# A change to a kernel

A Trainium2 kernel in raw Bass. Each change is traced through the code before it is run; then its result is given, and at the end why.

## The inputs

From the reference program:

~~~python
kernel_name = 'mk_decoder_postln_d2_seqx_r4_3348e7'
~~~

The reference program's inputs, by name, type and shape:

~~~text
x: float32 [1, 2048, 256]
ctx_1024: float32 [1, 1601, 256]
mask_BxS2_bf1: bool [1, 1601]
L0_attn_w_qkv: float32 [768, 256]
L0_attn_b_qkv: float32 [768]
L0_attn_w_out: float32 [256, 256]
L0_attn_b_out: float32 [256]
L0_xattn_wq_w: float32 [256, 256]
L0_xattn_wq_b: float32 [256]
L0_xattn_wk_w: float32 [256, 256]
L0_xattn_wk_b: float32 [256]
L0_xattn_wv_w: float32 [256, 256]
L0_xattn_wv_b: float32 [256]
L0_xattn_wo_w: float32 [256, 256]
L0_xattn_wo_b: float32 [256]
L0_ffn_norm_scale: float32 [256]
L0_ffn_gate_w: float32 [256, 8]
L0_ffn_gate_b: float32 [8]
L0_ffn_mlp1_w: float32 [8, 256, 1024]
L0_ffn_mlp1_b: float32 [8, 1024]
L0_ffn_mlp2_w: float32 [8, 512, 256]
L0_ffn_mlp2_b: float32 [8, 256]
L1_attn_Wq: float32 [256, 256]
L1_attn_bq: float32 [256]
L1_attn_Wk: float32 [256, 256]
L1_attn_bk: float32 [256]
L1_attn_Wv: float32 [256, 256]
L1_attn_bv: float32 [256]
L1_attn_Wo: float32 [256, 256]
L1_attn_bo: float32 [256]
L1_xattn_ln_gamma: float32 [256]
L1_xattn_ln_beta: float32 [256]
L1_xattn_w_q: float32 [256, 1024]
L1_xattn_w_kv: float32 [256, 2048]
L1_xattn_w_out: float32 [1024, 256]
L1_xattn_b_out: float32 [256]
L1_xattn_gate: float32 [1]
L1_ffn_weight: float8_e4m3fn [256, 256]
L1_ffn_weight_scale: float32 []
L1_ffn_bias: float32 [256]
~~~

## The kernel

This version passes the check below. Parts that the changes do not touch are left out, as marked.

~~~python
from contextlib import ExitStack
import concourse.bass as bass
from concourse import mybir
ALU = mybir.AluOpType
ACT = mybir.ActivationFunctionType
AX = mybir.AxisListType
F32 = mybir.dt.float32
BF16 = mybir.dt.bfloat16
I32 = mybir.dt.int32
U32 = mybir.dt.uint32
U8 = mybir.dt.uint8
RMAX = bass.bass_isa.ReduceOp.max
P = 128
D = 256
KC = D // P
S = 2048
NCTX = 1601
QT = S // P
# ... lines 19 to 22 left out
TOPK = 64
NEG = -1.0e18
SPLITS = ((0, 0), (0, 1), (0, 2), (1, 0), (1, 1), (2, 0))
STACK = DH * len(SPLITS)
MASK_ROW = STACK
SHIFT_ROW = STACK + 1
ROWS = STACK + 4
STEEP = 1.0e20
SLOTS = 4
# ... lines 32 to 34 left out
class Scope:
# ... lines 36 to 42 left out
    def sem(self, name):
        self.sems.append(self.nc.alloc_semaphore(f"{self.tag}_{name}"))
        return self.sems[-1]
# ... lines 46 to 49 left out
def load_inputs(nc, G, A):
    with ExitStack() as stack:
# ... lines 52 to 55 left out
        loaded, turns, evacs, ready = s.sem("loaded"), s.sem("turns"), s.sem("evacs"), s.sem("ready")
# ... lines 57 to 65 left out
        block = stack.enter_context(nc.Block())
# ... lines 67 to 80 left out
        def _(pe):
            pe.wait_ge(loaded, 5 * 16)
            for j, (srcs, _, _, _) in enumerate(jobs):
                if j >= 2:
                    pe.wait_ge(evacs, j - 1)
                at = 0
                for src, n in srcs:
                    mm = nc.tensor.transpose(turned[j % 2][:, at:at + n], src, G.ident[0:n, 0:n])
                    at += n
                mm.then_inc(turns, 1)
        @block.scalar
        def _(act):
            for j, (srcs, dst, c, at) in enumerate(jobs):
                act.wait_ge(turns, j + 1)
                n = sum(k for _, k in srcs)
                nc.scalar.activation(dst[:, c, at:at + n], turned[j % 2][:, 0:n], ACT.Copy).then_inc(evacs, 1)
# ... lines 97 to 101 left out
def project(nc, G, A, tag, srcT, nk, wq, wk, wv, bq, bk, bv, rope, mask, V):
    kt = tiles_of(nk)
    with ExitStack() as stack:
# ... lines 105 to 120 left out
        loaded, turned, w_ready = s.sem("loaded"), s.sem("turned"), s.sem("w_ready")
        formed, taken, v_formed, v_taken, split, rest_done, stored, masked, v_clear = (
            s.sem(x) for x in ("formed", "taken", "v_formed", "v_taken", "split", "rest_done",
                               "stored0", "masked", "v_clear"))
        stored = [stored, s.sem("stored1")]
        roped, r_chain = s.sem("roped"), s.sem("r_chain")
        n_loads = 6 + (16 if rope else 0) + (1 if mask is not None else 0)
        units = [(w, oc) for w in range(2) for oc in range(KC)]
        chunks = [tiles_of(S, CH) if w == 0 else tiles_of(nk, CH) for w, _ in units]
# ... lines 130 to 135 left out
        block = stack.enter_context(nc.Block())
        @block.sync
        def _(sp):
# ... lines 139 to 145 left out
            if mask is not None:
                sp.dma_start(maskb[:, 0:nk], mask.bitcast(U8)).then_inc(loaded, 16)
            for u, (w, oc) in enumerate(units):
                n = S if w == 0 else nk
# ... lines 150 to 200 left out
        def _(act):
# ... lines 202 to 216 left out
            for u, (w, oc) in enumerate(units):
                n = S if w == 0 else nk
                if not rope:
                    if u >= 2:
                        act.wait_ge(rest_done, 2 * (u - 1))
                    for c, (a, m) in enumerate(chunks[u]):
                        at = (ends[u - 1] if u else 0) + c
                        act.wait_ge(formed, at + 1)
                        nc.scalar.activation(full[:, u % 2, a:a + m], banks[at % 4][:, 0:m], ACT.Copy,
# ... lines 226 to 243 left out
        def _(dve):
            if rope:
                dve.wait_ge(loaded, n_loads * 16)
            for u, (w, oc) in enumerate(units):
                n = S if w == 0 else nk
                if rope:
                    scale = 0.25 if w == 0 else 1.0
                    for c, (a, m) in enumerate(chunks[u]):
                        at = (ends[u - 1] if u else 0) + c
                        dve.wait_ge(formed, at + 1)
                        if at:
                            dve.wait_ge(roped, at)
                        nc.vector.scalar_tensor_tensor(out=part[:, 0, 0:m], in0=banks[(2 * at) % 4][:, 0:m],
                                                       scalar=scale, in1=cos[:, a:a + m], op0=ALU.mult,
                                                       op1=ALU.mult).then_inc(r_chain, 1)
                        nc.vector.scalar_tensor_tensor(out=part[:, 1, 0:m], in0=banks[(2 * at + 1) % 4][:, 0:m],
                                                       scalar=scale, in1=sin[:, a:a + m], op0=ALU.mult,
                                                       op1=ALU.mult).then_inc(taken, 1)
                        dve.wait_ge(r_chain, at + 1)
                        dve.wait_ge(taken, at + 1)
                        nc.vector.tensor_tensor(full[:, u % 2, a:a + m], part[:, 0, 0:m], part[:, 1, 0:m],
                                                ALU.add).then_inc(roped, 1)
                dve.wait_ge(split, 3 * u + 1)
                if rope:
                    dve.wait_ge(roped, ends[u])
                nc.vector.tensor_tensor(rest[:, 0:n], full[:, u % 2, 0:n], parts[:, u % 2, 0, 0:n],
                                        ALU.subtract).then_inc(rest_done, 1)
                dve.wait_ge(split, 3 * u + 2)
                nc.vector.tensor_tensor(rest[:, 0:n], rest[:, 0:n], parts[:, u % 2, 1, 0:n],
                                        ALU.subtract).then_inc(rest_done, 1)
            dve.wait_ge(v_clear, 4)
            if mask is not None:
                dve.wait_ge(loaded, n_loads * 16)
                nc.vector.tensor_scalar(maskf[:, 0:nk], maskb[:, 0:nk], 1.0, -NEG, ALU.subtract,
                                        ALU.mult).then_inc(masked, 1)
                dve.wait_ge(masked, 1)
            nc.vector.tensor_copy(G.mask_row[:], maskf[:]).then_inc(masked, 1)
def load_head(nc, G, eng, h, nk, Kb, Qm, Qt, sem):
    slot = h & (SLOTS - 1)
    count = 0
    for j, (qp, kp) in enumerate(SPLITS):
        rows = slice(j * DH, (j + 1) * DH)
        eng.dma_start(Kb[rows, bass.ds(slot * S, nk)], G.k_parts[kp, bass.ds(h * DH, DH), 0:nk]).then_inc(sem, 16)
        count += 1
        for Q in (Qm, Qt):
            if Q is not None:
                eng.dma_start(Q[rows, bass.ds(slot * S, S)], G.q_parts[qp, bass.ds(h * DH, DH), :]).then_inc(sem, 16)
                count += 1
    return count
def attend_top(nc, G, tag, nk, V):
    kt = tiles_of(nk)
    NKT = len(kt)
    key_chunks = tiles_of(nk, CH)
    NSEG = 64
    seg_w = nk // NSEG
# ... lines 299 to 307 stand in the diff
    with ExitStack() as stack:
        s = Scope(nc, stack, tag)
        Kb = s.sb("k_stack", [ROWS, SLOTS * S], BF16)
        Qm = s.sb("q_stack_max", [ROWS, SLOTS * S], BF16)
        Qt = s.sb("q_stack_cut", [ROWS, SLOTS * S], BF16)
        score = s.sb("score", [P, 4, nk])
        cands = [s.sb(f"cand{b}", [P, 8 * NSEG]) for b in range(4)]
        tops = [s.sb(f"top{b}", [P, TOPK]) for b in range(4)]
        top_full = s.sb("top_full", [P, TOPK])
        slack, slack_full = s.sb("slack", [P, 4]), s.sb("slack_full", [P, 1])
        flag = s.sb("flag", [P, 4, NFLAG])
        flag_row, anyflag = s.sb("flag_row", [1, NFLAG]), s.sb("anyflag", [1, 4])
        shift = s.sb("shift", [P, 4, 2])
        stat = s.sb("stat", [P, 2, QT])
        stat_head = s.sb("stat_head", [P, 2, QT])
        statT = s.sb("statT", [2 * QT, P])
        stat_rest = s.sb("stat_rest", [2 * QT, P])
        stat_parts = s.sb("stat_parts", [2 * QT, 3, P], BF16)
        minus = s.sb("minus", [P, P], BF16)
        drop = s.sb("drop", [P, 2, CH], BF16)
        prob = s.sb("prob", [P, 2, QC, CH])
        Vh = s.sb("v_head", [P, 2, 2 * DH])
        O_out = s.sb("o_out", [P, CH])
        sA = [s.ps(f"by_query{b}", [P, CH]) for b in range(2)]
        yP = [s.ps(f"less_max{b}", [P, CH]) for b in range(2)]
        xP = [s.ps(f"less_cut_ps{b}", [P, CH]) for b in range(2)]
        O = s.ps("o_sum", [P, CH])
        turned = s.ps("turned", [P, CH])
# ... lines 336 to 350 stand in the diff
            for sem, n in events:
                eng.wait_ge(sem, n)
            if eng in (nc.vector, nc.gpsimd, nc.sync):
                eng.sem_inc(passed, 1)
        def heads(eng, search, products, settle, turn, b_start, b_end):
            def head(ha, hb, before):
                for u in range(LAG):
                    if ha is not None:
                        search(ha, 0, u)
                    if before is not None and u < TAIL:
                        products(before, QT - LAG + u, (QT - LAG + u) % 2)
                    settle(hb + 1, 0, u)
                if before is not None:
                    b_end(before)
                turn(hb)
                b_start(hb)
                if ha is not None:
                    search(ha, 0, LAG)
                products(hb, 0, 0)
                if ha is not None:
                    settle(ha, 0, LAG)
                with eng.Fori(1, G4) as g:
                    for u in range(4):
                        if ha is not None:
                            search(ha, g, u)
                        products(hb, 4 * g + (u - LAG), (u - LAG) % 2)
                        if ha is not None:
                            settle(ha, g, u)
                if not TAIL:
                    b_end(hb)
            for u in range(4):
                search(0, 0, u)
                if u == LAG:
                    settle(0, 0, u)
            with eng.Fori(1, G4) as g:
                for u in range(4):
                    search(0, g, u)
                    settle(0, g, u)
            if TAIL:
                head(1, 0, None)
                with eng.Fori(1, H - 1) as h:
                    head(h + 1, h, h - 1)
                head(None, H - 1, H - 2)
                for j in range(QT - LAG, NKT):
                    products(H - 1, j, j % 2)
                b_end(H - 1)
            else:
                with eng.Fori(0, H - 1) as h:
                    head(h + 1, h, None)
                head(None, H - 1, None)
        def settled(h, g, u):
            return h * QT + 4 * g + u - LAG, (u - LAG) % 4
        @block.sync
        def _(sp):
            per_head = 3 * len(SPLITS) * 16
            def load(h):
                load_head(nc, G, sp, h, nk, Kb, Qm, Qt, loaded)
                hold(sp, (loaded, per_head * (h + 1) + SLOTS * 16))
            def stats(h):
                hold(sp, (st_split, h + 1))
                slot = h & (SLOTS - 1)
                for j in range(3):
                    row = slice(SHIFT_ROW + j, SHIFT_ROW + j + 1)
                    sp.dma_start(Qm[row, bass.ds(slot * S, S)], stat_parts[0:QT, j]).then_inc(st_loaded, 16)
# ... lines 415 to 424 stand in the diff
            with sp.Fori(2, H - 2) as h:
                stats(h)
                hold(sp, (o_formed, h - 1))
                load(h + 2)
            stats(H - 2)
# ... lines 430 to 445 stand in the diff
                n, v = settled(h, g, u)
                i = (4 * g + u - LAG) % QT if isinstance(g, int) else 4 * g + (u - LAG)
                top, cand = tops[v], cands[v]
                cut = top[:, TOPK - 1:TOPK]
                hold(pool, (extracted, n + 1), (any_taken, n - 4 + 1 + ANY_AHEAD))
                nc.gpsimd.tensor_scalar(slack[:, v:v + 1], cut, EASE - 1.0, None, ALU.mult).then_inc(eased, 1)
# ... lines 452 to 460 stand in the diff
                                        ALU.mult, ALU.max).then_inc(eased, 1)
                hold(pool, (eased, 3 * n + 3))
                nc.gpsimd.tensor_copy(stat[:, :, bass.ds(i, 1)], shift[:, v, :].unsqueeze(2)).then_inc(flagged, 1)
            def products(h, j, b):
                m = h * NKT + j
                hold(pool, (pv_done, m - 2 + 1 + PV_AHEAD))
                nc.gpsimd.tensor_copy(Vh[:, b], V[:, bass.ds(j, 1), bass.ds(h, 1), :]).then_inc(staged, 1)
            def nothing(*where):
                pass
            heads(pool, nothing, products, settle, nothing, nothing, nothing)
        @block.tensor
        def _(pe):
            pe.wait_ge(ready, READY)
            def search(h, g, u):
                if isinstance(g, int) and g == 0 and u == 0:
                    hold(pe, (loaded, 3 * len(SPLITS) * 16 * (h + 1) + SLOTS * 16))
                n = h * QT + 4 * g + u
                slot = h & (SLOTS - 1)
                for c, (a, w) in enumerate(key_chunks):
                    hold(pe, (a_taken, 4 * n + c - 2 + 1 + A_AHEAD))
                    nc.tensor.matmul(sA[c % 2][:, 0:w],
                                     Qt[0:SHIFT_ROW, bass.ds(slot * S + (4 * g + u) * P, P)],
                                     Kb[0:SHIFT_ROW, bass.ds(slot * S + a, w)],
                                     start=True, stop=True).then_inc(a_formed, 1)
            def settle(h, g, u):
                n, v = settled(h, g, u)
                hold(pe, (flagged, FLAG_STEPS * (n + 1)), (any_taken, n + ANY_AHEAD))
                nc.tensor.matmul(turned[0:1, FLAG_AT:FLAG_AT + NFLAG], G.ones[:, 0:1], flag[:, v],
                                 start=True, stop=True).then_inc(any_formed, 1)
            def by_key(h, j, sums_before):
                m = h * NKT + j
                slot = h & (SLOTS - 1)
                key = Kb[:, bass.ds(slot * S + j * P, P)]
                def less(Q, bank, c, last):
                    return nc.tensor.matmul(bank[c % 2][:], key, Q[:, bass.ds(slot * S + c * CH, CH)],
                                            start=True, stop=last)
                def less_cut(c):
                    hold(pe, (x_taken, 4 * m + c - 2 + 1 + X_AHEAD))
                    less(Qt, xP, c, True).then_inc(x_formed, 1)
                def less_max(c):
                    hold(pe, (y_taken, 4 * m + c - 2 + 1 + Y_AHEAD))
                    less(Qm, yP, c, False)
# ... lines 503 to 516 left out
            def sums(h, j, b):
                m = h * NKT + j
# ... lines 519 to 524 left out
            def products(h, j, b):
                first = isinstance(j, int) and j == 0
                if first:
                    hold(pe, (st_loaded, 96 * (h + 1) + 16))
                by_key(h, j, (lambda: None) if first else (lambda: sums(h, j - 1, 1 - b)))
            def turn(h):
                hold(pe, (stats_set, h + 1), (any_taken, (h + 1) * QT + ANY_AHEAD))
                nc.tensor.transpose(turned[0:2 * QT, 0:P], stat_head[:].rearrange("p a i -> p (a i)"), G.ident[:]).then_inc(st_turned, 1)
# ... lines 533 to 535 left out
            def b_end(h):
                sums(h, NKT - 1, (NKT - 1) % 2)
                hold(pe, (pv_done, (h + 1) * NKT + PV_AHEAD))
                pe.sem_inc(o_formed, 1)
            pe.sem_inc(pv_done, PV_AHEAD)
            pe.sem_inc(y_formed, DROP_AHEAD)
            heads(pe, search, products, settle, turn, b_start, b_end)
        @block.scalar
        def _(act):
            act.sem_inc(a_taken, A_AHEAD)
            act.sem_inc(y_taken, Y_AHEAD)
            act.sem_inc(x_taken, X_AHEAD)
            act.sem_inc(o_taken, O_AHEAD)
            act.sem_inc(any_taken, ANY_AHEAD)
            act.sem_inc(o_stored, 16)
            act.wait_ge(ready, READY)
# ... lines 552 to 557 left out
            def settle(h, g, u):
                n, v = settled(h, g, u)
                hold(act, (any_formed, n + 1))
                nc.scalar.activation(flag_row[:], turned[0:1, FLAG_AT:FLAG_AT + NFLAG], ACT.Copy,
                                     accum_out=anyflag[:, v:v + 1]).then_inc(any_taken, 1)
            def products(h, j, b):
                m = h * NKT + j
# ... lines 565 to 570 left out
                    nc.scalar.activation(prob[:, b, c], yP[c % 2][:], ACT.Exp).then_inc(y_taken, 1)
                hold(act, (pv_done, m - 2 + 1 + PV_AHEAD))
                below(0)
                for c in range(1, QC):
                    below(c)
                    weigh(c - 1)
                weigh(QC - 1)
            def b_end(h):
                hold(act, (o_formed, h + 1),
                     (o_stored, 64 * h + 16))
                nc.scalar.activation(O_out[:], O[:], ACT.Copy).then_inc(o_taken, 1)
                hold(act, (o_taken, h + 1 + O_AHEAD))
                for c in range(QC):
                    act.dma_start(G.sums[bass.ds(h, 1), :, c * CH:(c + 1) * CH],
                                  O_out[32 * c:32 * (c + 1), :]).then_inc(o_stored, 16)
            heads(act, search, products, settle, lambda h: None, lambda h: None, b_end)
            act.wait_ge(o_stored, 64 * H + 16)
        @block.vector
        def _(dve):
            dve.sem_inc(s_free, S_AHEAD)
            dve.wait_ge(ready, READY)
            def tile(n, u, i2, h_done, h_turned):
                new, old = cands[u], cands[(u - 1) % 4]
                top = tops[(u - 1) % 4]
                count, other = chains[u % 2], chains[(u + 1) % 2]
                first = n is not None and i2 is None and u == 0
                SLICES = 2 * ROUNDS + 1
                def some_segments(r):
                    for j in range(NSEG * r // SLICES, NSEG * (r + 1) // SLICES):
                        if n is not None:
                            a, w = segs[j]
                            seg = nc.vector.max(new[:, j:8 * NSEG:NSEG], score[:, u, a:a + w])
                            if j == NSEG - 1:
                                seg.then_inc(other, 1)
                if n is not None:
                    hold(dve, (a_taken, 4 * (n + 1) + A_AHEAD))
                if first:
                    for r in range(SLICES):
# ... lines 609 to 619 stand in the diff
                    dve.wait_ge(count, at)
                    last = r == 2 * ROUNDS - 2
                    if r % 2 == 0:
                        ins = nc.vector.max(some, part)
                    else:
                        ins = nc.vector.match_replace(part, some, part, -3.0e38)
                    ins.then_inc(extracted if last else count, 1)
                    at += 1
                    some_segments(r + 1)
                    if r == CHECK_AFTER and i2 is not None:
                        check(H * QT - 2 if n is None else n - 2, (u - 2) % 4, i2)
                        if h_done is not None:
                            nc.vector.tensor_copy(stat_head[:], stat[:]).then_inc(stats_set, 1)
                some_segments(2 * ROUNDS)
                dve.sem_clear(count)
            CHECK_AFTER = 9
            def check(n, u, i):
                hold(dve, (any_taken, n + 1 + ANY_AHEAD))
                found = dve.value_load(anyflag[0:1, u:u + 1].bitcast(I32))
                with dve.If(found > 0):
                    dve.sem_clear(full_chain)
                    for r in range(2 * ROUNDS - 1):
                        some = top_full[:, 8 * (r // 2):8 * (r // 2) + 8]
                        if r:
                            dve.wait_ge(full_chain, r)
                        if r % 2 == 0:
                            nc.vector.max(some, score[:, u]).then_inc(full_chain, 1)
                        else:
                            nc.vector.match_replace(score[:, u], some, score[:, u], -3.0e38).then_inc(full_chain, 1)
                    at = 2 * ROUNDS - 1
                    dve.wait_ge(full_chain, at)
                    cut = top_full[:, TOPK - 1:TOPK]
                    nc.vector.tensor_scalar(slack_full[:], cut, EASE - 1.0, None, ALU.mult).then_inc(full_chain, 1)
                    nc.vector.tensor_scalar(stat[:, 0, bass.ds(i, 1)], top_full[:, 0:1], -1.0, None,
                                            ALU.mult).then_inc(full_chain, 1)
                    dve.wait_ge(full_chain, at + 2)
                    nc.vector.tensor_scalar(stat[:, 1, bass.ds(i, 1)], cut, -EASE - 1.0, slack_full[:],
                                            ALU.mult, ALU.max).then_inc(full_chain, 1)
                    dve.wait_ge(full_chain, at + 3)
                dve.sem_inc(s_free, 1)
            def split_shifts(h):
                dve.sem_clear(turn_chain)
                hold(dve, (st_turned, h + 1),
                     (st_loaded, 96 * h + 16))
                nc.vector.tensor_copy(statT[:], turned[0:2 * QT, 0:P]).then_inc(turn_chain, 1)
                dve.wait_ge(turn_chain, 1)
                nc.vector.tensor_copy(stat_parts[:, 0], statT[:]).then_inc(turn_chain, 1)
                dve.wait_ge(turn_chain, 2)
                nc.vector.tensor_tensor(stat_rest[:], statT[:], stat_parts[:, 0], ALU.subtract).then_inc(turn_chain, 1)
                dve.wait_ge(turn_chain, 3)
                nc.vector.tensor_copy(stat_parts[:, 1], stat_rest[:]).then_inc(turn_chain, 1)
                dve.wait_ge(turn_chain, 4)
                nc.vector.tensor_tensor(stat_rest[:], stat_rest[:], stat_parts[:, 1], ALU.subtract).then_inc(turn_chain, 1)
                dve.wait_ge(turn_chain, 5)
                nc.vector.tensor_copy(stat_parts[:, 2], stat_rest[:]).then_inc(st_split, 1)
                hold(dve, (st_split, h + 1))
            def group(h, g, first, prev_head):
# ... lines 677 to 693 stand in the diff
            split_shifts(H - 1)
def finish(nc, G, A, tag, wo, bo, den_eps):
    with ExitStack() as stack:
        s = Scope(nc, stack, tag)
        w_rows, wT = s.sb("w_rows", [P, KC, D]), s.sb("wT", [P, KC, D])
        bias = s.sb("bias", [1, D])
        num, den = s.sb("num", [P, KC, S]), s.sb("den", [P, KC, S])
        banks = [s.ps(f"bank{b}", [P, CH]) for b in range(4)]
        loaded, turned, w_ready, normed, formed, added = (s.sem(x) for x in (
            "loaded", "turned", "w_ready", "normed", "formed", "added"))
        block = stack.enter_context(nc.Block())
        LOADS = (2 + 2 * H) * 16
        STEPS = KC * (3 if den_eps else 2)
        @block.sync
        def _(sp):
            sp.dma_start(w_rows[:], wo.rearrange("(c p) d -> p c d", p=P)).then_inc(loaded, 16)
            sp.dma_start(bias[:], bo).then_inc(loaded, 16)
            for h in range(H):
                c, r = divmod(h * DH, P)
                sp.dma_start(num[r:r + DH, c], G.sums[h, 0:DH]).then_inc(loaded, 16)
                sp.dma_start(den[r:r + DH, c], G.sums[h, DH:2 * DH]).then_inc(loaded, 16)
        @block.tensor
        def _(pe):
            pe.wait_ge(loaded, LOADS)
            for ic in range(KC):
                for oc in range(KC):
                    mm = nc.tensor.transpose(banks[0][:, ic * D + oc * P:ic * D + (oc + 1) * P],
                                             w_rows[:, oc, ic * P:(ic + 1) * P], G.ident[:])
            mm.then_inc(turned, 1)
            pe.wait_ge(w_ready, 1)
            pe.wait_ge(normed, STEPS)
            for t in range(QT):
                if t >= 4:
                    pe.wait_ge(added, t - 3)
                bank = banks[t % 4][:, 0:D]
                for c in range(KC):
                    nc.tensor.matmul(bank, num[:, c, t * P:(t + 1) * P], wT[:, c], start=(c == 0), stop=False)
                nc.tensor.matmul(bank, G.ones[0:1, 0:P], bias[:], start=False, stop=True).then_inc(formed, 1)
# ... lines 732 to 753 left out
def layer_norm(nc, G, A, tag, out=None, affine=None):
    with ExitStack() as stack:
# ... lines 756 to 766 left out
        stats, agg, rooted, inv, normed, turned, taken, stored, loaded = (s.sem(x) for x in (
            "stats", "agg", "rooted", "inv", "normed", "turned", "taken", "stored", "loaded"))
        jobs = [(c, g) for g in range(0, QT, 4) for c in range(KC)]
        block = stack.enter_context(nc.Block())
# ... lines 771 to 827 left out
def attend_causal(nc, G, tag, V):
    with ExitStack() as stack:
        s = Scope(nc, stack, tag)
        Kb = s.sb("k_stack", [ROWS, SLOTS * S], BF16)
        Qm = s.sb("q_stack", [ROWS, SLOTS * S], BF16)
# ... lines 833 to 839 left out
        O_out = s.sb("o_out", [P, CH])
# ... lines 841 to 844 left out
        (ready, loaded, a_formed, a_taken, y_formed, y_taken, staged, pv_done, o_formed, o_taken,
         o_stored, chain, maxed, stats_set, st_turned, st_split, st_loaded, passed) = (s.sem(x) for x in (
             "ready", "loaded", "a_formed", "a_taken", "y_formed", "y_taken", "staged", "pv_done",
             "o_formed", "o_taken", "o_stored", "chain", "maxed", "stats_set", "st_turned", "st_split",
             "st_loaded", "passed"))
        A_AHEAD, Y_AHEAD, PV_AHEAD, O_AHEAD, M_AHEAD = 4, 2, 2, 1, 1
        READY = 6
        LAG = 4
        PER_HEAD = 2 * QC * (QC + 1)
        block = stack.enter_context(nc.Block())
        def hold(eng, *events):
            for sem, n in events:
                eng.wait_ge(sem, n)
            if eng in (nc.vector, nc.gpsimd, nc.sync):
                eng.sem_inc(passed, 1)
# ... lines 860 to 863 left out
        def heads(eng, step, a_end=None, b_end=None):
# ... lines 865 to 878 left out
            with eng.Fori(0, H - 1) as h:
# ... lines 880 to 882 left out
        def _(sp):
            per_head = 2 * len(SPLITS) * 16
            def load(h):
                load_head(nc, G, sp, h, S, Kb, Qm, None, loaded)
                hold(sp, (loaded, per_head * (h + 1) + SLOTS * 16))
            def stats(h):
                hold(sp, (st_split, h + 1))
                slot = h & (SLOTS - 1)
                for j in range(3):
                    row = slice(SHIFT_ROW + j, SHIFT_ROW + j + 1)
                    sp.dma_start(Qm[row, bass.ds(slot * S, S)], stat_parts[0:QT, j]).then_inc(st_loaded, 16)
                hold(sp, (st_loaded, 48 * (h + 1) + 16))
            sp.sem_inc(st_loaded, 16)
            sp.wait_ge(ready, READY)
            for slot in range(SLOTS):
                sp.dma_start(Kb[MASK_ROW:MASK_ROW + 1, slot * S:(slot + 1) * S], G.mask_row[:]).then_inc(loaded, 16)
            for h in range(SLOTS):
# ... lines 900 to 902 left out
            with sp.Fori(2, H - 2) as h:
# ... lines 904 to 909 left out
        def _(pool):
            nc.gpsimd.memset(Kb[:], 0.0).then_inc(ready, 1)
            pool.wait_ge(ready, 1)
            nc.gpsimd.memset(Kb[MASK_ROW:ROWS, :], 1.0).then_inc(ready, 1)
            pool.wait_ge(ready, 2)
            nc.gpsimd.memset(Qm[MASK_ROW:ROWS, :], 1.0).then_inc(ready, 1)
# ... lines 916 to 918 left out
            nc.gpsimd.memset(O_out[:], 0.0).then_inc(ready, 1)
            pool.wait_ge(ready, 5)
            nc.gpsimd.memset(part_max[:], 0.0).then_inc(ready, 1)
            pool.wait_ge(ready, READY)
# ... lines 923 to 929 left out
        def _(pe):
            pe.sem_inc(pv_done, PV_AHEAD)
            pe.wait_ge(ready, READY)
            def by_query(h, i, c):
                L, ii, slot = i // 4, i % 4, h & (SLOTS - 1)
                hold(pe, (a_taken, a_index(h, L, ii) + c - 4 + 1 + A_AHEAD))
                bank = sA[(a_index(0, L, ii) + c) % 4]
                mm = nc.tensor.matmul(bank[:], Qm[0:SHIFT_ROW, bass.ds(slot * S + i * P, P)],
                                      Kb[0:SHIFT_ROW, bass.ds(slot * S + c * CH, CH)],
# ... lines 939 to 943 left out
            def by_key(h, i, c):
                L, ii, slot = i // 4, i % 4, h & (SLOTS - 1)
                hold(pe, (y_taken, b_index(h, L, ii) + c - L - 2 + 1 + Y_AHEAD))
                bank = yP[(i % 2 * (QC - L) + c - L) % 2]
                mm = nc.tensor.matmul(bank[:], Kb[:, bass.ds(slot * S + i * P, P)],
                                      Qm[:, bass.ds(slot * S + c * CH, CH)], start=True, stop=(c > L))
# ... lines 950 to 961 left out
            def head(ha, hb):
                if ha is not None:
                    hold(pe, (loaded, 2 * len(SPLITS) * 16 * (ha + 1) + SLOTS * 16))
# ... lines 965 to 967 left out
                if hb is not None:
                    b_start(hb)
                    hold(pe, (st_loaded, 48 * (hb + 1) + 16))
# ... lines 971 to 986 left out
            def b_end(h):
                sums(h, QT - 1)
                hold(pe, (pv_done, (h + 1) * QT + PV_AHEAD))
                pe.sem_inc(o_formed, 1)
            def a_end(h):
                hold(pe, (stats_set, h + 1))
                nc.tensor.transpose(turned[0:32, 0:P], stat[:], G.ident[:]).then_inc(st_turned, 1)
            head(0, None)
            with pe.Fori(0, H - 1) as h:
# ... lines 996 to 998 left out
        def _(act):
            act.sem_inc(y_taken, Y_AHEAD)
            act.sem_inc(o_taken, O_AHEAD)
            act.sem_inc(o_stored, 16)
            act.wait_ge(ready, READY)
# ... lines 1004 to 1011 left out
            def b_end(h):
                hold(act, (o_formed, h + 1),
                     (o_stored, 64 * h + 16))
                nc.scalar.activation(O_out[:], O[:], ACT.Copy).then_inc(o_taken, 1)
                hold(act, (o_taken, h + 1 + O_AHEAD))
                for c in range(QC):
                    act.dma_start(G.sums[bass.ds(h, 1), :, c * CH:(c + 1) * CH],
                                  O_out[32 * c:32 * (c + 1), :]).then_inc(o_stored, 16)
# ... lines 1020 to 1022 left out
        def _(dve):
            dve.sem_inc(a_taken, A_AHEAD)
            dve.sem_inc(maxed, M_AHEAD)
            dve.wait_ge(ready, READY)
# ... lines 1027 to 1038 left out
            def a_end(h):
                hold(dve, (maxed, (h + 1) * QT + M_AHEAD))
                dve.sem_inc(stats_set, 1)
                dve.sem_clear(chain)
                hold(dve, (st_turned, h + 1),
                     (st_loaded, 48 * h + 16))
# ... lines 1045 to 1054 left out
                nc.vector.tensor_copy(stat_parts[:, 2], stat_rest[:]).then_inc(st_split, 1)
                hold(dve, (st_split, h + 1))
# ... lines 1057 to 1061 left out
def moe_gate(nc, G, A, M):
    with ExitStack() as stack:
# ... lines 1064 to 1083 left out
        (loaded, squared, rooted, inv, scaled, turned, taken, small_formed, small_taken, logged, step, expd,
         weighed, w_turned, w_taken, y_formed, added) = (s.sem(x) for x in (
# ... lines 1086 to 1089 left out
        block = stack.enter_context(nc.Block())
# ... lines 1091 to 1198 left out
def moe_experts(nc, G, A, M):
    HT = HID // P
    with ExitStack() as stack:
# ... lines 1202 to 1210 left out
        (g_formed, l_formed, g_taken, l_taken, sigged, gated, hidden, y_formed, y_taken, passed) = (
            s.sem(x) for x in ("g_formed", "l_formed", "g_taken", "l_taken", "sigged", "gated",
                               "hidden", "y_formed", "y_taken", "passed"))
        w_loaded = [s.sem(f"w_loaded{u}") for u in range(2)]
        G_AHEAD, H_AHEAD, Y_AHEAD = 2, 2, 4
        block = stack.enter_context(nc.Block())
        def hold(eng, *events):
            for sem, n in events:
                eng.wait_ge(sem, n)
            if eng in (nc.gpsimd, nc.sync):
                eng.sem_inc(passed, 1)
        def pairs(eng, body):
            with eng.Fori(0, EXPERTS // 2) as ep:
                for u in range(2):
                    with eng.Fori(0, QC // 2) as cc:
                        body(ep, u, cc, (ep * 2 + u) * (QC // 2) + cc)
        @block.sync
        def _(sp):
# ... lines 1229 to 1237 left out
            with sp.Fori(1, EXPERTS // 2) as ep:
# ... lines 1239 to 1278 left out
        def _(pool):
            pool.sem_inc(gated, G_AHEAD)
# ... lines 1281 to 1288 left out
        def _(dve):
            dve.sem_inc(g_taken, G_AHEAD)
            dve.sem_inc(l_taken, G_AHEAD)
            dve.sem_inc(hidden, H_AHEAD)
            dve.sem_inc(y_taken, Y_AHEAD)
# ... lines 1294 to 1329 left out
XSLOTS = 2
X_MASK, X_SHIFT = XH, XH + 1
XROWS = XH + 2
def project_wide(nc, G, A, V):
    kt = tiles_of(NCTX)
    with ExitStack() as stack:
# ... lines 1336 to 1342 left out
        loaded, v_loaded, formed, taken, split, rest_done, v_formed, v_taken, v_clear = (s.sem(x) for x in (
            "loaded", "v_loaded", "formed", "taken", "split", "rest_done", "v_formed", "v_taken", "v_clear"))
        stored = [s.sem(f"stored{b}") for b in range(2)]
# ... lines 1346 to 1351 left out
        block = stack.enter_context(nc.Block())
# ... lines 1353 to 1394 left out
        def _(act):
            for u, (w, oc) in enumerate(units):
# ... lines 1397 to 1400 left out
                for c, (a, m) in enumerate(chunks[u]):
                    at = (ends[u - 1] if u else 0) + c
                    act.wait_ge(formed, at + 1)
                    nc.scalar.activation(full[:, u % 2, a:a + m], banks[at % 4][:, 0:m], ACT.Copy,
# ... lines 1405 to 1421 left out
def attend_wide(nc, G, V):
    kt = tiles_of(NCTX)
    NKT = len(kt)
    key_chunks = tiles_of(NCTX, CH)
    NCH = len(key_chunks)
    LAG = QT - NKT
    with ExitStack() as stack:
        s = Scope(nc, stack, "l1xc")
        k32, q32 = s.sb("k32", [XROWS, XSLOTS * NKT * P]), s.sb("q32", [XROWS, XSLOTS * S])
# ... lines 1431 to 1437 left out
        O_out = s.sb("o_out", [P, 3, CH])
# ... lines 1439 to 1443 left out
        (ready, a_loaded, b_loaded, a_formed, a_taken, y_formed, y_taken, k_staged, v_staged, pv_done,
         o_formed, o_taken, o_stored, maxed, stats_set, st_turned, st_out, st_loaded, passed) = (s.sem(x) for x in (
             "ready", "a_loaded", "b_loaded", "a_formed", "a_taken", "y_formed", "y_taken", "k_staged",
             "v_staged", "pv_done", "o_formed", "o_taken", "o_stored", "maxed", "stats_set", "st_turned",
             "st_out", "st_loaded", "passed"))
        AHEAD = 2
        F_AHEAD = 2 * QC
        READY = 11
        A_LOADS, B_LOADS = 5 * 16, 2 * 16
        block = stack.enter_context(nc.Block())
        def hold(eng, *events):
            for sem, n in events:
                eng.wait_ge(sem, n)
            if eng in (nc.vector, nc.gpsimd, nc.sync):
                eng.sem_inc(passed, 1)
        def heads(eng, step, a_end=None, b_start=None, b_end=None):
# ... lines 1460 to 1462 left out
            def head(ha, hb):
                if b_start and hb is not None:
                    b_start(hb)
                if hb is None:
                    with eng.Fori(0, QT // 2) as g:
                        pair(ha, None, g)
                else:
                    with eng.Fori(0, NKT // 2) as g:
                        pair(ha, hb, g)
                    pair(ha, hb, NKT // 2, last=True)
                    if ha is not None:
                        for g in range(NKT // 2 + 1, QT // 2):
# ... lines 1475 to 1480 left out
            with eng.Fori(0, H - 1) as h:
# ... lines 1482 to 1484 left out
        def _(sp):
            def load_a(h):
                at = bass.ds((h & (XSLOTS - 1)) * S, S)
                atk = bass.ds((h & (XSLOTS - 1)) * S, NCTX)
                rows = bass.ds(h * XH, XH)
                sp.dma_start(qa[0:XH, at], G.wide_q_parts[0, rows, :]).then_inc(a_loaded, 16)
                sp.dma_start(qa[XH:P, at], G.wide_q_parts[1, rows, :]).then_inc(a_loaded, 16)
# ... lines 1492 to 1495 left out
            def load_b(h):
                slot = h & (XSLOTS - 1)
                rows = bass.ds(h * XH, XH)
                sp.dma_start(k32[0:XH, bass.ds(slot * NKT * P, NCTX)], G.wide_k[rows, 0:NCTX]).then_inc(b_loaded, 16)
                sp.dma_start(q32[0:XH, bass.ds(slot * S, S)], G.wide_q[rows, :]).then_inc(b_loaded, 16)
                hold(sp, (b_loaded, B_LOADS * (h + 1)))
            def stats(h):
                hold(sp, (st_out, h + 1))
                slot = h & (XSLOTS - 1)
                sp.dma_start(q32[X_SHIFT:X_SHIFT + 1, bass.ds(slot * S, S)], statT[0:QT]).then_inc(st_loaded, 16)
                hold(sp, (st_loaded, 16 * (h + 1) + 16))
            sp.sem_inc(st_loaded, 16)
            sp.wait_ge(ready, READY)
# ... lines 1509 to 1513 left out
            with sp.Fori(1, H - 1) as h:
                hold(sp, (stats_set, h))
# ... lines 1516 to 1521 left out
        def _(pool):
            last = NCTX - (NKT - 1) * P
            steps = [(k32[:], 0.0), (k32[X_MASK:XROWS], 1.0), (q32[X_MASK:XROWS], 1.0), (km[:], 0.0),
                     (stat[:], 0.0), (O_out[:], 0.0), (part_max[:], 0.0)]
            for slot in range(XSLOTS):
                at = slot * NKT * P
                steps += [(k32[X_MASK:X_MASK + 1, at:at + NCTX], 0.0),
                          (k32[X_MASK:X_MASK + 1, at + NCTX:at + NKT * P], NEG)]
# ... lines 1530 to 1534 left out
            assert len(steps) == READY
            def step(ha, hb, g, u):
                if hb is not None:
                    i = 2 * g + u
                    m = hb * NKT + i
# ... lines 1540 to 1543 left out
                    nc.gpsimd.tensor_copy(Kh[:, u], k32[:, bass.ds(slot * NKT * P + i * P, P)]).then_inc(k_staged, 1)
# ... lines 1545 to 1547 left out
            def b_start(h):
                hold(pool, (pv_done, h * NKT + AHEAD))
            heads(pool, step, b_start=b_start)
        @block.tensor
        def _(pe):
            pe.sem_inc(pv_done, AHEAD)
            pe.sem_inc(y_formed, F_AHEAD)
            pe.wait_ge(ready, READY)
# ... lines 1556 to 1564 left out
            def by_key(h, g, u, c):
                m = h * NKT + 2 * g + u
# ... lines 1567 to 1581 left out
            def step(ha, hb, g, u):
                m = hb * NKT + 2 * g + u
                hold(pe, (k_staged, m + 1))
                first = isinstance(g, int) and g == 0 and u == 0
                for c in range(QC):
# ... lines 1587 to 1589 left out
                    if not first and c % 2:
                        sums(m - 1, 1 - u, c - 1)
                        sums(m - 1, 1 - u, c)
            def head(ha, hb):
# ... lines 1594 to 1599 left out
                hold(pe, (st_loaded, 16 * (hb + 1) + 16))
                for u in range(2):
                    step(ha, hb, 0, u)
                with pe.Fori(1, NKT // 2) as g:
                    for u in range(2):
                        step(ha, hb, g, u)
                step(ha, hb, NKT // 2, 0)
# ... lines 1607 to 1613 left out
            def b_end(h):
                for c in range(QC):
                    sums((h + 1) * NKT - 1, (NKT - 1) % 2, c)
                hold(pe, (pv_done, (h + 1) * NKT + AHEAD))
                pe.sem_inc(o_formed, 1)
            def a_end(h):
                hold(pe, (stats_set, h + 1))
                nc.tensor.transpose(turned[0:32, 0:P], stat[:], G.ident[:]).then_inc(st_turned, 1)
            hold(pe, (a_loaded, A_LOADS))
            with pe.Fori(0, QT) as i:
# ... lines 1624 to 1626 left out
            with pe.Fori(0, H - 1) as h:
# ... lines 1628 to 1630 left out
        def _(act):
            act.sem_inc(y_taken, AHEAD)
            act.sem_inc(o_taken, 1)
            act.sem_inc(o_stored, 16)
            act.wait_ge(ready, READY)
            def step(ha, hb, g, u):
                if hb is not None:
                    m = hb * NKT + 2 * g + u
# ... lines 1639 to 1642 left out
            def b_start(h):
                hold(act, (pv_done, h * NKT + AHEAD))
            def b_end(h):
                hold(act, (o_formed, h + 1), (o_stored, 128 * h + 16))
                for b in range(2):
                    nc.scalar.activation(O_out[:, b], O[b][:], ACT.Copy)
                nc.scalar.activation(O_out[:, 2], Den[:], ACT.Copy).then_inc(o_taken, 1)
                hold(act, (o_taken, h + 2))
                for c in range(QC):
                    half = (c % 2) * XH
                    act.dma_start(G.wide_sums[bass.ds(h, 1), 0:XH, c * CH:(c + 1) * CH],
                                  O_out[half:half + XH, c // 2]).then_inc(o_stored, 16)
                    act.dma_start(G.wide_sums[bass.ds(h, 1), XH:XH + 32, c * CH:(c + 1) * CH],
                                  O_out[32 * c:32 * (c + 1), 2]).then_inc(o_stored, 16)
# ... lines 1657 to 1659 left out
        def _(dve):
            dve.sem_inc(a_taken, AHEAD)
            dve.sem_inc(maxed, 1)
            dve.wait_ge(ready, READY)
# ... lines 1664 to 1674 left out
            def a_end(h):
                dve.sem_inc(stats_set, 1)
                hold(dve, (st_turned, h + 1), (st_loaded, 16 * h + 16))
# ... lines 1678 to 1680 left out
def finish_wide(nc, G, A):
    with ExitStack() as stack:
# ... lines 1683 to 1689 left out
        w_loaded, inv, normed, gated, gate_ready, formed, added = (s.sem(x) for x in (
            "w_loaded", "inv", "normed", "gated", "gate_ready", "formed", "added"))
        loaded = [s.sem(f"loaded{b}") for b in range(2)]
        block = stack.enter_context(nc.Block())
# ... lines 1694 to 1736 left out
def fp8_linear(nc, G, A):
    with ExitStack() as stack:
# ... lines 1739 to 1753 left out
        (loaded, step, w_set, turned, taken, spread_formed, spread_set, quant, formed, added, based) = (
            s.sem(x) for x in ("loaded", "step", "w_set", "turned", "taken", "spread_formed", "spread_set",
                               "quant", "formed", "added", "based"))
        jobs = [(c, g) for g in range(0, QT, 4) for c in range(KC)]
        block = stack.enter_context(nc.Block())
# ... lines 1759 to 1765 left out
        def _(pe):
# ... lines 1767 to 1774 left out
            for j, (c, g) in enumerate(jobs):
# ... lines 1776 to 1778 left out
                for k in range(4):
                    at = (g + k) * D + c * P
                    mm = nc.tensor.transpose(banks[(j + 1) % 2][:, k * P:(k + 1) * P], y[:, at:at + P], G.ident[:])
# ... lines 1782 to 1800 left out
        def _(dve):
            count = [0]
            def then(ins):
                count[0] += 1
                ins.then_inc(step, 1)
                dve.wait_ge(step, count[0])
# ... lines 1807 to 1847 left out
    G = Resident()
    with ExitStack() as stack:
        s = Scope(nc, stack, "keep")
        G.x_tok = s.sb("x_tok", [P, QT, D])
        G.xT = s.sb("xT", [P, KC, S])
        G.ctxT = s.sb("ctxT", [P, KC, NCTX])
        G.ident = s.sb("ident", [P, P])
        G.identb = s.sb("identb", [P, P], BF16)
        G.band = s.sb("band", [P, 2, 3 * P + CH], BF16)
        G.ones = s.sb("ones", [P, CH])
        G.zerob = s.sb("zerob", [P, CH], BF16)
        G.mask_row = s.sb("mask_row", [1, S], BF16)
        G.q_parts = nc.dram_tensor("q_parts", (3, D, S), BF16, kind="Internal").ap()
        G.k_parts = nc.dram_tensor("k_parts", (3, D, S), BF16, kind="Internal").ap()
        G.wide_q = nc.dram_tensor("wide_q", (XI, S), F32, kind="Internal").ap()
        G.wide_k = nc.dram_tensor("wide_k", (XI, S), F32, kind="Internal").ap()
        G.wide_q_parts = nc.dram_tensor("wide_q_parts", (2, XI, S), BF16, kind="Internal").ap()
        G.wide_k_parts = nc.dram_tensor("wide_k_parts", (2, XI, S), BF16, kind="Internal").ap()
        G.wide_sums = nc.dram_tensor("wide_sums", (H, XH + 32, S), F32, kind="Internal").ap()
        G.sums = nc.dram_tensor("sums", (H, 2 * DH, S), F32, kind="Internal").ap()
# ... lines 1868 to 1946 left out
~~~

## The check

Each version is built for the chip and then run in the instruction-level simulator with its race detector on. The run must end, and the outputs must be finite and agree with the reference within bounds. A version can fail by a data race, a semaphore race, a deadlock, NaN or inf, wrong values, a read of memory that it has not written, or a refusal by the build. The simulator fills memory that was never written with NaN and refuses most reads of bytes that still belong to an earlier tile. The race detector takes semaphore waits and drains, with what follows from them, as order. Queue order serves between TensorE's matmuls and transposes, except in the row-tile case below; on another engine it does not order a compute instruction's write after an earlier compute instruction's read, whatever the distance. It also counts as data races, when nothing orders them, two engines on one PSUM bank and 32-partition quadrant, reads included; two matmuls from different row tiles of one tiling mode into one bank and quadrant; and two Pool instructions in which different Q7 cores both read or both write the same 16 partitions, the cores being counted from each operand's start partition. A wait on an engine's compute instruction covers its earlier compute instructions. Most reads of SBUF or PSUM bytes last written under another tensor's name are refused, padding included.

## Change 1, to the kernel above

~~~diff
--- before.py
+++ after.py
@@ -299,9 +299,8 @@
     segs = [(j * seg_w, seg_w if j < NSEG - 1 else nk - j * seg_w) for j in range(NSEG)]
     ROUNDS = TOPK // 8
     RANK2, RANK3, RANK4, RANK8 = NSEG, 2 * NSEG, 3 * NSEG, 7 * NSEG
-    DEEP_LAST = RANK4 + 7
-    UPTO = [RANK2] * 3 + [RANK3] * 2 + [DEEP_LAST] * 3
-    NFLAG = NSEG + 3
+    UPTO = [RANK2] * 3 + [RANK3] * 2 + [RANK4] * 2 + [8 * NSEG]
+    NFLAG = NSEG + 5
     G4 = QT // 4
     LAG = 3
     TAIL = NKT - (QT - LAG)
@@ -336,15 +335,15 @@
         FLAG_AT = 2 * P
         (ready, loaded, a_formed, a_taken, s_free, x_formed, x_taken, y_formed, y_taken, staged,
          pv_done, o_formed, o_taken, o_stored, extracted, eased, flagged, any_formed, any_taken, stats_set,
-         st_turned, st_split, st_loaded, passed) = (s.sem(x) for x in (
+         st_turned, st_split, st_loaded, passed, rows_set) = (s.sem(x) for x in (
              "ready", "loaded", "a_formed", "a_taken", "s_free", "x_formed", "x_taken", "y_formed", "y_taken",
              "staged", "pv_done", "o_formed", "o_taken", "o_stored", "extracted", "eased", "flagged", "any_formed",
-             "any_taken", "stats_set", "st_turned", "st_split", "st_loaded", "passed"))
+             "any_taken", "stats_set", "st_turned", "st_split", "st_loaded", "passed", "rows_set"))
         chains = [s.sem("chain0"), s.sem("chain1")]
         full_chain, turn_chain = s.sem("full_chain"), s.sem("turn_chain")
         A_AHEAD, S_AHEAD, Y_AHEAD, X_AHEAD, PV_AHEAD, O_AHEAD, DROP_AHEAD, ANY_AHEAD = 2, 4, 2, 2, 2, 1, 2, 4
-        READY = 6
-        FLAG_STEPS = 4
+        READY = 5
+        FLAG_STEPS = 3
         EASE = 2.0 ** -21
         block = stack.enter_context(nc.Block())
         def hold(eng, *events):
@@ -415,10 +414,12 @@
                     sp.dma_start(Qt[row, bass.ds(slot * S, S)], stat_parts[QT:2 * QT, j]).then_inc(st_loaded, 16)
                 hold(sp, (st_loaded, 96 * (h + 1) + 16))
             sp.sem_inc(st_loaded, 16)
-            sp.wait_ge(ready, READY)
+            load_head(nc, G, sp, 0, nk, Kb, Qm, Qt, loaded)
+            sp.wait_ge(rows_set, 1)
             for slot in range(SLOTS):
                 sp.dma_start(Kb[MASK_ROW:MASK_ROW + 1, slot * S:(slot + 1) * S], G.mask_row[:]).then_inc(loaded, 16)
-            for h in range(SLOTS):
+            hold(sp, (loaded, per_head + SLOTS * 16))
+            for h in range(1, SLOTS):
                 load(h)
             stats(0)
             stats(1)
@@ -430,16 +431,15 @@
             stats(H - 1)
         @block.gpsimd
         def _(pool):
-            nc.gpsimd.memset(Kb[:], 0.0).then_inc(ready, 1)
-            pool.wait_ge(ready, 1)
-            nc.gpsimd.memset(Kb[MASK_ROW:ROWS, :], 1.0).then_inc(ready, 1)
-            pool.wait_ge(ready, 2)
+            nc.gpsimd.memset(Kb[MASK_ROW:ROWS, :], 1.0).then_inc(rows_set, 1)
+            if nk < S:
+                spare = Kb[0:MASK_ROW, :].rearrange("p (s n) -> p s n", s=SLOTS)[:, :, nk:NKT * P]
+                nc.gpsimd.memset(spare, 0.0).then_inc(ready, 1)
+            else:
+                pool.sem_inc(ready, 1)
+            nc.gpsimd.memset(Qt[MASK_ROW:ROWS, :], 1.0).then_inc(ready, 1)
             nc.gpsimd.memset(Qm[MASK_ROW:ROWS, :], 1.0).then_inc(ready, 1)
-            pool.wait_ge(ready, 3)
-            nc.gpsimd.memset(Qt[MASK_ROW:ROWS, :], 1.0).then_inc(ready, 1)
-            pool.wait_ge(ready, 4)
             nc.gpsimd.memset(O_out[:], 0.0).then_inc(ready, 1)
-            pool.wait_ge(ready, 5)
             nc.gpsimd.tensor_scalar(minus[:], G.ident[:], -1.0, None, ALU.mult).then_inc(ready, 1)
             pool.wait_ge(ready, READY)
             def settle(h, g, u):
@@ -452,9 +452,7 @@
                 nc.gpsimd.tensor_scalar(shift[:, v, 0:1], top[:, 0:1], -1.0, None, ALU.mult).then_inc(eased, 1)
                 nc.gpsimd.tensor_scalar(flag[:, v, 0:NSEG], cand[:, RANK8:RANK8 + NSEG], cut, None,
                                         ALU.is_ge).then_inc(flagged, 1)
-                nc.gpsimd.tensor_scalar(flag[:, v, NSEG:NSEG + 1], cand[:, DEEP_LAST:DEEP_LAST + 1], cut, None,
-                                        ALU.is_ge).then_inc(flagged, 1)
-                nc.gpsimd.tensor_scalar(flag[:, v, NSEG + 1:NSEG + 3], top[:, 23:40:16], cut, None,
+                nc.gpsimd.tensor_scalar(flag[:, v, NSEG:NSEG + 5], top[:, 23:56:8], cut, None,
                                         ALU.is_lt).then_inc(flagged, 1)
                 hold(pool, (eased, 3 * n + 2))
                 nc.gpsimd.tensor_scalar(shift[:, v, 1:2], cut, -EASE - 1.0, slack[:, v:v + 1],
@@ -609,11 +607,10 @@
                         some_segments(r)
                     return
                 dve.wait_ge(count, 1)
-                nc.vector.max(old[:, RANK4:RANK4 + 8], old[:, RANK4:8 * NSEG]).then_inc(count, 1)
                 some_segments(0)
                 if h_turned is not None:
                     split_shifts(h_turned)
-                at = 2
+                at = 1
                 for r in range(2 * ROUNDS - 1):
                     some = top[:, 8 * (r // 2):8 * (r // 2) + 8]
                     part = old[:, 0:UPTO[r // 2]]
@@ -677,17 +674,15 @@
                 for u in range(4):
                     n = h * QT + 4 * g + u
                     if isinstance(g, int):
-                        i2 = (u - 2) % QT if u >= 2 or not first else None
+                        i2 = (4 * g + u - 2) % QT if u >= 2 or not first else None
                     else:
                         i2 = 4 * g + (u - 2)
                     tile(n, u, i2, prev_head if u == 1 else None, prev_head if u == 2 else None)
-            group(0, 0, True, None)
-            with dve.Fori(1, G4) as g:
-                group(0, g, False, None)
+            for g in range(G4):
+                group(0, g, g == 0, None)
             with dve.Fori(0, H - 1) as h:
-                group(h + 1, 0, False, h)
-                with dve.Fori(1, G4) as g:
-                    group(h + 1, g, False, None)
+                for g in range(G4):
+                    group(h + 1, g, False, h if g == 0 else None)
             tile(None, 0, QT - 2, None, None)
             check(H * QT - 1, 3, QT - 1)
             nc.vector.tensor_copy(stat_head[:], stat[:]).then_inc(stats_set, 1)
~~~

### Trace

1. The diff, hunk by hunk.
 - Constants: `DEEP_LAST` goes; `UPTO` becomes [64]*3+[128]*2+[192]*2+[512]; `NFLAG` goes from 67 to 69, resizing `flag`, `flag_row` and the `turned` slice.
 - Semaphores: `rows_set` is added, `READY` goes 6 to 5, `FLAG_STEPS` 4 to 3.
 - SP: head 0 is loaded before any readiness wait, then `rows_set`, the mask-row DMAs, and heads 1 to 3.
 - Pool setup: the whole-`Kb` memset is replaced by a spare-column memset; order is `Kb` rows, spare, `Qt` rows, `Qm` rows, `O_out`, `minus`. The waits between them go.
 - Pool settle: two flag instructions (deep and 23:40:16) become one over `top[:, 23:56:8]`.
 - Vector tile: the deep `max` goes and `at` starts at 1.
 - Vector groups: the inner `Fori(1, G4)` becomes a Python loop; `i2` gains `4 * g`.

2. Does the narrower search still give the true cut? `new[:, j:8*NSEG:NSEG]` puts rank r of segment j at (r-1)*64+j. Rounds 0 to 2 draw from rank 1, rounds 3 and 4 from ranks 1 and 2, rounds 5 and 6 from ranks 1 to 3, round 7 from all 512. Round 7 takes the 8 largest left, so nothing remaining in `cands` exceeds `top[63]`. Extracted values below the cut would show at the smallest of a round: indices 23, 31, 39, 47, 55. `range(23,56,8)` has exactly these five, matching columns 64 to 68 of `NFLAG`=69. A hidden ninth element of a segment is caught by `cand[:, RANK8:...] >= cut`. Is RANK8 damaged first? The last replacement is r=13, part 0:192; r=14 is a `max` only. Columns 448 to 511 are intact. A flag sends the tile to the full search, so values stay right.

3. Vector counting. The last segment puts `count` at 1. r=0 waits 1 and raises it to 2; r=7 waits 8; r=14 waits 15 and increments `extracted`. `sem_clear(count)` follows a wait on the last count increment. With the deep `max` gone its wait is not needed: r=0 reads columns 0:64 written by the previous tile's segments, covered by `dve.wait_ge(count, 1)`. The closing lines are those two waits.

4. Is `flagged` consistent? Settle now increments it for the rank-8 flags, the rank-order flags and the `stat` copy: 3 per tile. PE waits `FLAG_STEPS * (n + 1)`: 3 at n=0, 768 at n=255 if H is 16. `eased` stays at 3 per tile, so 3n+2 and 3n+3 hold. `turned[0:1, 256:325]` lies inside a 512-column bank.

5. Unrolled groups. g=0, u=0 with `first` gives `i2` None; g=0, u=2 gives 0; g=1, u=0 gives 2; g=3, u=3 gives 13. For later heads, g=0, u=0 gives (-2)%16=14 and u=1 gives 15, the preceding head's last tiles. `h_done` and `h_turned` are passed only for g=0, as before. `stat_head` is copied at u=1, after the check with i=15. The sequence of tiles matches the rolled one. More `value_load` sites are traced (14+16+2); how the builder gives them registers is not printed.

6. SP start. `load_head` for h=0 writes `Kb[0:96, 0:nk]` and `Qm`, `Qt` rows 0:96. From `O_out[32 * c:32 * (c + 1)]` against sums of 2*DH rows, DH=16, so STACK=96, MASK_ROW=96, SHIFT_ROW=97, ROWS=100. Pool's memsets touch rows 96:100 and, for nk<S, columns nk to NKT*128 of each slot; for nk=1601 that is 1601:1664. No byte is shared with the loads. The mask-row DMA overwrites row 96, which Pool wrote with 1.0; `sp.wait_ge(rows_set, 1)` orders it. `loaded` reaches 18*16+64=352, which is `per_head + SLOTS * 16`; PE waits 288*(h+1)+64=352. Consistent.

7. Is any key column read unwritten? `by_key` reads `Kb[:, slot*S + j*P, P]` up to column NKT*128. Columns to nk come from the load, the rest from the spare memset, row 96 from the mask row over all of S, rows 97:100 from the memset. `search` stops at nk. PE waits `ready` first. `stats` overwrites `Qm` and `Qt` rows 97 to 99; does that follow their memsets? It waits `st_split`, raised by Vector after `dve.wait_ge(ready, READY)`. Closed.

8. `READY`=5: spare (or `sem_inc`), `Qt`, `Qm`, `O_out`, `minus` make five. `Kb` rows are earlier on Pool, and `rows_set` is separate. Counts agree, and a wait on later Pool work covers it.

9. Pool setup neighbours, now with no wait among them. Operands are `Kb[96:100]`, `Kb[0:96]` spare, `Qt[96:100]`, `Qm[96:100]`, `O_out[0:128]`, `minus[0:128]`. No bytes overlap. But the check also counts two Pool instructions in which different Q7 cores both write the same 16 partitions, with cores counted from the operand's start partition. `Kb[MASK_ROW:ROWS]`, `Qt[...]`, `Qm[...]` start at 96, so their four partitions are written by core 0. The spare memset covers 0 to 95 with cores 0 to 5; it does not reach partition group 96 to 111. `nc.gpsimd.memset(O_out[:], 0.0)` starts at 0, so its core 6 writes partitions 96 to 111. Core 0 in the `Qm` memset and core 6 in the `O_out` memset both write that group.

10. Does anything order them? The removed lines `pool.wait_ge(ready, 3)` and `pool.wait_ge(ready, 4)` stood there; nothing does now until `pool.wait_ge(ready, READY)` after `minus`. The Trainium skill's GPSIMD page states that consecutive Pool instructions are not a barrier between Q7 cores; a core starts N+1 once its own share of N is done. Core 6 has no share of the `Qm` memset, so it can begin `O_out` while core 0 still writes 96 to 99. Could the rule mean only shared bytes? It names both-read pairs too, which would be harmless on shared bytes, so it concerns the partitions. `minus` against the row memsets, also with no wait between, makes the same pair on the write side.

11. Weighing. Search, flags, counts, initial contents and DMA order all close. The unordered Pool pair `Qm[96:100]` and `O_out[:]` stands on every schedule, at the very start of `attend_top`, before any value could go wrong. The forecast is a data race reported between Pool's setup instructions; the residual doubt is how the detector treats separate tensors.

Verdict before the run: it fails with a data race (chance of passing: 20 in 100).

### Result

The version failed with a data race.

~~~text
RaceCondition: Single-core race (core 0)
WRITE(l0xc_k_stack) without proper synchronization with prior op WRITE(l0xc_k_stack) that updates l0xc_loaded to 16, but this WRITE only waited on l0xc_loaded >= 0 since its last clear or decrement (3176 increments before that are not counted). The prior op is SDMA packets on HWDGE queue of SP (qSPDynamicHW) engines 0,1,2,3,4,5,6,7,8,9,10,11,12,13,14,15 (#336 on engine 0).
The two writes touch different bytes of one aligned 4-byte SBUF block, which the hardware read-modify-writes as a unit.
Prior Instruction I-3782 :  SP DMACopy out=[dt.bfloat16@l0xc_k_stack_set:[[8192, 16], [1, 1601]]] in=[dt.bfloat16@k_parts_set:[[2048, 16], [1, 1601]]] queue=qSPDynamicHW mode=Copy oob_is_err=True cce_op=AluOpType.bypass single_packet=False ant_dge_precooked=True  update:S[l0xc_loaded]+=16
Current Instruction I-4069 :  PL Memset out=[dt.bfloat16@l0xc_k_stack_set+1601:[[8192, 96], [2048, 4], [1, 63]]] mode=Const constant=0  update:S[l0xc_ready]++1
~~~

## Trying a fix

The message pairs SP load I-3782, bf16 columns 0 to 1600 of `k_stack`, with Pool memset I-4069, which starts at column 1601. Byte 3202 is not a multiple of four, so column 1600 (bytes 3200-3201) and column 1601 share a read-modify-write block. The change moved `load_head(... 0 ...)` ahead of every wait, unordered with `spare`; heads 1 to 3 wait only for `rows_set`, which precedes `spare`. A repair must order `spare` before all loads. Putting it before the `rows_set` memset, and SP's wait before head 0, needs no new semaphore. Separately, step 9's unordered pair remains: core 0 writes partitions 96-99 in the row memsets, core 6 writes 96-111 in `O_out`. `pool.wait_ge(ready, 3)` orders them. `attend_wide` stages its keys in F32, so an odd column count splits no word.

~~~diff
--- before.py
+++ after.py
@@ -415,6 +415,6 @@
                 hold(sp, (st_loaded, 96 * (h + 1) + 16))
             sp.sem_inc(st_loaded, 16)
+            sp.wait_ge(rows_set, 1)
             load_head(nc, G, sp, 0, nk, Kb, Qm, Qt, loaded)
-            sp.wait_ge(rows_set, 1)
             for slot in range(SLOTS):
                 sp.dma_start(Kb[MASK_ROW:MASK_ROW + 1, slot * S:(slot + 1) * S], G.mask_row[:]).then_inc(loaded, 16)
@@ -432,5 +432,4 @@
         @block.gpsimd
         def _(pool):
-            nc.gpsimd.memset(Kb[MASK_ROW:ROWS, :], 1.0).then_inc(rows_set, 1)
             if nk < S:
                 spare = Kb[0:MASK_ROW, :].rearrange("p (s n) -> p s n", s=SLOTS)[:, :, nk:NKT * P]
@@ -438,6 +437,8 @@
             else:
                 pool.sem_inc(ready, 1)
+            nc.gpsimd.memset(Kb[MASK_ROW:ROWS, :], 1.0).then_inc(rows_set, 1)
             nc.gpsimd.memset(Qt[MASK_ROW:ROWS, :], 1.0).then_inc(ready, 1)
             nc.gpsimd.memset(Qm[MASK_ROW:ROWS, :], 1.0).then_inc(ready, 1)
+            pool.wait_ge(ready, 3)
             nc.gpsimd.memset(O_out[:], 0.0).then_inc(ready, 1)
             nc.gpsimd.tensor_scalar(minus[:], G.ident[:], -1.0, None, ALU.mult).then_inc(ready, 1)
~~~

SP's wait on `rows_set` now covers `spare` as earlier Pool work, so every load follows the memset on its shared word. At `pool.wait_ge(ready, 3)` exactly three increments exist: `spare` or `sem_inc`, `Qt`, `Qm`; `READY` stays 5 and no wait closes a cycle. `spare` uses cores 0 to 5 on partitions 0 to 95, apart from row 96. The remaining risk is a later fault in the search or unrolled groups, hidden by this early stop; their counts close. Chance of passing: 83 in 100.

The patched version passed the check.

The run confirms the reordered memset and SP's wait; the patched version was not run on a chip. The patch cures the fault and gives up head 0's overlap with the spare and `Kb` row memsets; the row memset needed no such order. `pool.wait_ge(ready, 3)` was not run alone, so its need is not proven by a run. "wait only for `rows_set`" is false: heads 1 to 3 also wait for `loaded`, which does not cover `spare`. "A repair must order `spare` before all loads" is too strict: `spare` after the loads would order the two writers as well. The sentence on `attend_wide` holds for `k32` alone: `load_a` also takes `NCTX` columns with `atk`, `wide_k_parts` is in BF16, and the lines that use `atk` are left out, so the printed code does not settle that case.

## Why change 1 failed

The deciding rule comes from the message: a DMA's write and a Pool memset in one aligned 4-byte SBUF block, with nothing to order them, conflict even on different bytes, because the hardware read-modify-writes it as a unit. Before the change, a whole-`Kb` memset and `sp.wait_ge(ready, READY)` stood ahead of every load. By that statement about the hardware, a chip could lose key column 1600 or the zero beside it if the writes overlap.

The trace in hindsight. The forecast of a data race was right, but by a wrong cause: the trace settled on Pool's setup pair in steps 9 and 10.

Step 6 decided the miss: "No byte is shared with the loads" holds for bytes, but it stopped there and did not ask about the aligned word.

Step 11 is false twice. "initial contents and DMA order all close": the head 0 load has no wait against `spare`. The race is "reported between Pool's setup instructions": the current instruction is Pool's memset, but the prior one is an SP DMACopy.

The second fault, `Qm` rows on core 0 against `O_out` on core 6, is a real hazard; the result did not report it. The patched version has `pool.wait_ge(ready, 3)` between them, which also stands before `minus`, so it lacks that fault.

To carry over. When a change replaces a full memset by one that starts where a DMA's columns end, compute the boundary in bytes for the dtype. If the boundary is not a multiple of four bytes, as after an odd bf16 count, the two writers share a 4-byte SBUF word and must be ordered, or the boundary moved.
